# A change to a kernel

A Trainium2 kernel in raw Bass. Each change is traced through the code before it is run; then its result is given, and at the end why.

## The inputs

The reference program's inputs, by name, type and shape:

~~~text
L0_attn_x: float32 [4, 1024, 128]
L0_attn_W_qkv_v: float32 [32, 128]
L0_attn_W_qkv_u: float32 [384, 32]
L0_attn_W_o_v: float32 [32, 128]
L0_attn_W_o_u: float32 [128, 32]
L0_ffn_gate_w1: float32 [128, 128]
L0_ffn_gate_b1: float32 [128]
L0_ffn_gate_w2: float32 [8, 128]
L0_ffn_gate_b2: float32 [8]
L0_ffn_W1: float32 [512, 128]
L0_ffn_b1: float32 [512]
L0_ffn_W2: float32 [128, 512]
L0_ffn_b2: float32 [128]
L0_ffn_TW1: float32 [8, 512, 128]
L0_ffn_Tb1: float32 [8, 512]
L0_ffn_TW2: float32 [8, 128, 512]
L0_ffn_Tb2: float32 [8, 128]
L1_attn_Wq: float32 [128, 128]
L1_attn_Wk: float32 [128, 128]
L1_attn_Wv: float32 [128, 128]
L1_ffn_Wqkv: float32 [6, 128, 3072]
L1_ffn_q_scale: float32 [6, 64]
L1_ffn_k_scale: float32 [6, 64]
L1_ffn_Wo: float32 [6, 1024, 128]
L1_ffn_ln_g: float32 [6, 128]
L1_ffn_ln_b: float32 [6, 128]
L1_ffn_W1: float32 [6, 128, 682]
L1_ffn_b1: float32 [6, 682]
L1_ffn_W2: float32 [6, 341, 128]
L1_ffn_b2: float32 [6, 128]
~~~

## The kernel

This version passes the check below. Parts that the changes do not touch are left out, as marked.

~~~python
from contextlib import ExitStack
import concourse.bass as bass
import numpy as np
from concourse import mybir
F32 = mybir.dt.float32
BF16 = mybir.dt.bfloat16
ALU = mybir.AluOpType
ACT = mybir.ActivationFunctionType
AX_X = mybir.AxisListType.X
P = 128
BATCH, SEQ, DIM = 4, 1024, 128
TOKENS = BATCH * SEQ
TILES = TOKENS // P
TPB = SEQ // P
CH = 512
CHUNKS = TOKENS // CH
HEADS = 16
HD = DIM // HEADS
RANK = 32
FF, EXPERTS = 512, 8
DEPTH, DH, WIN = 6, 64, 32
INNER = HEADS * DH
# ... lines 23 to 25 left out
PARTS = 6
Q_PART = (0, 0, 1, 1, 0, 2)
K_PART = (0, 1, 0, 1, 2, 0)
KROWS = PARTS * HD
GH = 4
GROUPS = BATCH * HEADS // GH
SM_SCALE = 1.0 / float(np.sqrt(np.float32(HD)))
FIRST = 1
def ds(start, n):
    return bass.ds(start, n)
def semaphores(nc, ctx, tag):
# ... lines 37 to 40 left out
    def sem(name, start=FIRST):
        taken.append(nc.alloc_semaphore(f"{tag}_{name}"))
        if start:
            nc.sync.sem_inc(taken[-1], start)
        return taken[-1]
    ctx.callback(clear)
    return sem
# ... lines 48 to 65 left out
def build(nc, A, out_dram):
    with ExitStack() as whole:
        def keep(name, shape, dt=F32):
            return whole.enter_context(nc.sbuf_tensor(name, shape, dt))
# ... lines 70 to 74 left out
        q_parts = nc.dram_tensor("q_parts", [BATCH * P, PARTS, SEQ], BF16, kind="Internal").ap()
        k_parts = nc.dram_tensor("k_parts", [BATCH * P, PARTS, SEQ], BF16, kind="Internal").ap()
        with ExitStack() as ctx:
            loaded = semaphores(nc, ctx, "s0")("loaded", 0)
            with nc.Block() as block:
                @block.sync
                def _(sp):
# ... lines 82 to 85 left out
                def _(dve):
                    nc.vector.memset(ones[:, :], 1.0 / DIM)
                    nc.vector.memset(eps[:, :], EPS)
        with ExitStack() as ctx:
            vals = ctx.enter_context(nc.sbuf_tensor("a1_vals", [P, TILES, HEADS, HD + 1], F32))
# ... lines 91 to 95 left out
        with ExitStack() as ctx:
            vals = ctx.enter_context(nc.sbuf_tensor("a2_vals", [P, TILES, HEADS, HD + 1], F32))
# ... lines 98 to 101 left out
        XS = keep("XS", [P, BATCH * (SEQ + 1)])
        windowed(nc, A, XT, ident, ones, eps, XS)
        last_norm(nc, XT, XS, ones, eps, out_dram)
def project(nc, A, tag, XT, X0, vals, q_parts, k_parts, low_rank):
    with ExitStack() as ctx:
        def sb(name, shape, dt=F32):
            return ctx.enter_context(nc.sbuf_tensor(f"{tag}p_{name}", shape, dt))
        sem = semaphores(nc, ctx, f"{tag}p")
        KD = RANK if low_rank else DIM
        wdown = sb("wdown", [DIM, RANK])
        w = sb("w", [KD, 3 * DIM])
        src = sb("src", [KD, CH])
        part = sb("part", [P, 2, 3, CH], BF16)
# ... lines 115 to 117 left out
        p_v = ctx.enter_context(nc.psum_tensor(f"{tag}p_pv", [P, 4, DIM], F32))
        weights, down, src_ready = sem("weights", 0), sem("down"), sem("src_ready")
        projected, first, rest1 = sem("projected"), sem("first"), sem("rest1")
        second, third, v_ready, v_kept = sem("second"), sem("third"), sem("v_ready"), sem("v_kept")
        stored = [sem("q_stored", 0), sem("k_stored", 0)]
        with nc.Block() as block:
            @block.sync
            def _(sp):
# ... lines 126 to 132 left out
                for c in range(CHUNKS):
                    b, col = c // 2, c % 2 * CH
                    for s, (order, dst) in enumerate(((Q_PART, q_parts), (K_PART, k_parts))):
                        sp.wait_ge(third, 2 * c + s + 1 + FIRST)
                        for g, j in enumerate(order):
                            sp.dma_start(dst[b * P:(b + 1) * P, g, col:col + CH],
                                         part[:, s, j, :]).then_inc(stored[s], 16)
# ... lines 140 to 142 left out
            def _(pe):
                pe.wait_ge(weights, 32 if low_rank else 48)
                with pe.Fori(0, CHUNKS) as c:
# ... lines 146 to 151 left out
                    for s in range(2):
                        nc.tensor.matmul(p_qk[:, s, :], w[:, s * DIM:(s + 1) * DIM], src[:, :],
                                         start=True, stop=True).then_inc(projected, 1)
                    pe.wait_ge(v_kept, c + FIRST)
                    for t in range(4):
                        mm = nc.tensor.matmul(p_v[:, t, :], src[:, t * P:(t + 1) * P],
                                              w[:, 2 * DIM:3 * DIM], start=True, stop=True)
                    mm.then_inc(v_ready, 1)
            @block.scalar
            def _(act):
                with act.Fori(0, CHUNKS) as c:
                    if low_rank:
                        act.wait_ge(down, c + 1 + FIRST)
                        act.wait_ge(v_ready, c + FIRST)
                        nc.scalar.copy(src[:, :], p_src[0:RANK, :]).then_inc(src_ready, 1)
                    else:
                        act.wait_ge(v_ready, c + FIRST)
                        nc.scalar.copy(src[:, :], XT[:, ds(c * CH + X0, CH)]).then_inc(src_ready, 1)
                    act.wait_ge(v_ready, c + 1 + FIRST)
                    nc.scalar.copy(vals[:, ds(c * 4, 4), :, 0:HD],
                                   p_v[:, :, :].rearrange("p t (h d) -> p t h d", h=HEADS)).then_inc(v_kept, 1)
            @block.vector
            def _(dve):
                ones_col = vals[:, :, :, HD:HD + 1].rearrange("p t h o -> p (t h) o")
                nc.vector.memset(ones_col, 1.0)
                for c in range(CHUNKS):
                    for s in range(2):
                        n = 2 * c + s
                        dve.wait_ge(projected, n + 1 + FIRST)
                        if c:
                            dve.wait_ge(stored[s], c * PARTS * 16)
                        nc.vector.tensor_copy(part[:, s, 0, :], p_qk[:, s, :]).then_inc(first, 1)
                        dve.wait_ge(first, n + 1 + FIRST)
                        nc.vector.tensor_tensor(rest[:, s, 0, :], p_qk[:, s, :], part[:, s, 0, :],
                                                ALU.subtract).then_inc(rest1, 1)
                        dve.wait_ge(rest1, n + 1 + FIRST)
                        nc.vector.tensor_copy(part[:, s, 1, :], rest[:, s, 0, :]).then_inc(second, 1)
                        dve.wait_ge(second, n + 1 + FIRST)
# ... lines 190 to 204 stand in the diff
        mrow = sb("mrow", [GH * TPB, 3, P], BF16)
        mrest = sb("mrest", [GH * TPB, P])
        osum = sb("osum", [P, CH])
        rsum = sb("rsum", [P, 4 * GH, 1])
        cmask = sb("cmask", [P, 3, P])
        cmaskb = sb("cmaskb", [P, 3, P], BF16)
        p_s = ctx.enter_context(nc.psum_tensor(f"{tag}_ps", [P, PAIRED, 2, CH], F32))
        p_r = ctx.enter_context(nc.psum_tensor(f"{tag}_pr", [P, 3, CH], F32))
        p_o = ctx.enter_context(nc.psum_tensor(f"{tag}_po", [P, CH], F32))
        if causal:
            steps = [(hq, kt, max(0, kt * P - hq * CH)) for hq in range(2) for kt in range(4 * hq + 4)]
            chunks = [(h, qt, kc, min(CH, (qt + 1) * P - kc * CH)) for qt in range(TPB)
                      for h in range(GH) for kc in range(qt * P // CH + 1)]
        else:
            steps = [(hq, kt, 0) for hq in range(2) for kt in range(TPB)]
# ... lines 220 to 237 stand in the diff
                ring.append(("out", 1))
            if s == NS - 3:
                ring.append(("rows", 0))
        ring += [("none", 0)] * (-len(ring) % 3)
        at = {use: i for i, use in enumerate(ring)}
        def turned(use):
# ... lines 244 to 250 stand in the diff
        scores, exped, weighted = sem("scores"), sem("exped"), sem("weighted", FIRST + 1)
        o_kept, o_turned, o_inv, o_stored = sem("o_kept"), sem("o_turned"), sem("o_inv"), sem("o_stored")
        v_ready, cast, zeroed, ones_set = sem("v_ready"), sem("cast"), sem("zeroed"), sem("ones_set")
        with nc.Block() as block:
# ... lines 255 to 299 stand in the diff
                    h, qt, kc, width = chunks[k]
                    dve.wait_ge(maxima, g * NC + (k + 1) + FIRST)
                    nc.vector.reduce_max(mpart[:, h, qt, kc:kc + 1], p_r[:, at["chunk", k] % 3, 0:width],
                                         AX_X).then_inc(max_read, 1)
                def finish_maxima(g):
                    dve.wait_ge(max_read, (g + 1) * NC + FIRST)
                    nc.vector.tensor_reduce(mcol[:, :], mpart[:, :, :, :].rearrange("p h q c -> p (h q) c"),
                                            AX_X, ALU.max).then_inc(m_all, 1)
                    dve.wait_ge(m_turned, g + 1 + FIRST)
                    rows = rows_bank()
                    nc.vector.tensor_copy(mrow[:, 0, :], rows).then_inc(m_lead, 1)
                    dve.wait_ge(m_lead, g + 1 + FIRST)
                    nc.vector.tensor_tensor(mrest[:, :], rows, mrow[:, 0, :], ALU.subtract).then_inc(m_left, 1)
                    dve.wait_ge(m_left, g + 1 + FIRST)
                    nc.vector.tensor_copy(mrow[:, 1, :], mrest[:, :]).then_inc(m_mid, 1)
                    dve.wait_ge(m_mid, g + 1 + FIRST)
                    nc.vector.tensor_tensor(mrow[:, 2, :], mrest[:, :], mrow[:, 1, :],
                                            ALU.subtract).then_inc(m_split, 1)
                def normalise(u, half, pos):
                    dve.wait_ge(o_turned, u + 2 + FIRST)
                    nc.vector.reciprocal(rsum[:, :, :],
                                         turned(("out", 1 - half))[:, :, :, HD:HD + 1].rearrange("p a h o -> p (a h) o")).then_inc(o_inv, 1)
                    dve.wait_ge(o_inv, u + 2 + FIRST)
                    tile, head = pos
                    dst = attn[:, ds(tile + 4 * half, 4), ds(head * HD, GH * HD)]
                    nc.vector.tensor_tensor(
                        dst.rearrange("p a (h d) -> p a h d", h=GH),
                        turned(("out", 1 - half))[:, :, :, 0:HD],
                        rsum[:, :, :].rearrange("p (a h) o -> p a h o", a=4).broadcast_to([P, 4, GH, HD]),
# ... lines 329 to 349 stand in the diff
                pe.wait_ge(cast, 1 + FIRST)
                pe.wait_ge(ones_set, 1 + FIRST)
                def bank_free(use, g):
                    i = at[use] - 3
                    while ring[i][0] == "none" or g is None and ring[i][0] == "out":
                        i -= 3
                    what, k = ring[i]
                    before = i < 0
                    if g is None:
                        if not before and what == "chunk":
                            pe.wait_ge(max_read, k + 1 + FIRST)
                    elif what == "chunk":
                        pe.wait_ge(max_read, (g if before else g + 1) * NC + k + 1 + FIRST)
                    elif what == "out":
# ... lines 364 to 375 stand in the diff
                    mm.then_inc(maxima, 1)
                def turn_maxima(g):
# ... lines 378 to 412 stand in the diff
                    bank_free(use, g)
                    dst = turned(use)
                    for t in range(4):
# ... lines 416 to 473 stand in the diff
                dst = turned(use)
                for t in range(4):
                    mm = nc.tensor.transpose(dst[:, t, :, :].rearrange("p h d -> p (h d)"),
                                             osum[:, t * P:(t + 1) * P], ident[:, :])
                mm.then_inc(o_turned, 1)
            @block.scalar
            def _(act):
                def rows_of(par, g):
                    act.wait_ge(m_split, g + 1 + FIRST)
                    for j in range(3):
                        r = KROWS + j
                        act.dma_start(QS[r:r + 1, par, :, :].rearrange("p h t -> p (h t)")
                                      .rearrange("p (r c) -> p r c", c=P),
                                      mrow[:, j, :]).then_inc(m_stored, 16)
                def keep_out(u, before):
# ... lines 489 to 514 stand in the diff
    with ExitStack() as ctx:
        def sb(name, shape, dt=F32):
            return ctx.enter_context(nc.sbuf_tensor(f"{tag}f_{name}", shape, dt))
        sem = semaphores(nc, ctx, f"{tag}f")
        stage = sb("stage", [P, CH])
        turned = sb("turned", [P, CH])
        low = sb("low", [RANK, CH])
        wdown = sb("wdown", [DIM, RANK])
        wup = sb("wup", [RANK, DIM])
        resid, sq, sd = sb("resid", [P, CH]), sb("sq", [P, CH]), sb("sd", [P, CH])
        p_t = ctx.enter_context(nc.psum_tensor(f"{tag}f_pt", [P, CH], F32))
        p_low = ctx.enter_context(nc.psum_tensor(f"{tag}f_plow", [P, CH], F32))
        p_y = ctx.enter_context(nc.psum_tensor(f"{tag}f_py", [P, CH], F32))
        stat = ctx.enter_context(nc.psum_tensor(f"{tag}f_stat", [P, 2, CH], F32))
        ln = {k: sem(f"ln_{k}") for k in ("resid", "mean", "sq", "var", "sd", "inv", "cent", "out")}
        weights, staged, t_done, t_kept, low_done, low_kept, y_done = (
            sem("weights", 0), sem("staged"), sem("t_done"), sem("t_kept"), sem("low_done"), sem("low_kept"),
            sem("y_done"))
        with nc.Block() as block:
            if low_rank:
                @block.sync
                def _(sp):
# ... lines 537 to 539 left out
            def _(pe):
                if low_rank:
                    pe.wait_ge(weights, 32)
                with pe.Fori(0, CHUNKS) as c:
                    pe.wait_ge(staged, c + 1 + FIRST)
                    pe.wait_ge(ln["resid"], c + FIRST)
                    for t in range(4):
                        mm = nc.tensor.transpose(p_t[:, t * P:(t + 1) * P], stage[:, t * P:(t + 1) * P],
                                                 ident[:, :])
                    mm.then_inc(t_done, 1)
# ... lines 550 to 558 left out
            def _(act):
                with act.Fori(0, CHUNKS) as c:
                    if low_rank:
                        act.wait_ge(t_done, c + 1 + FIRST)
                        nc.scalar.copy(turned[:, :], p_t[:, :]).then_inc(t_kept, 1)
                        act.wait_ge(low_done, c + 1 + FIRST)
                        nc.scalar.copy(low[:, :], p_low[0:RANK, :]).then_inc(low_kept, 1)
                    layer_norm_act(nc, act, stat, sd, eps, ln, c)
            @block.vector
            def _(dve):
                with dve.Fori(0, CHUNKS) as c:
# ... lines 570 to 578 left out
def expert_ffn(nc, A, XT, X0, ones, eps):
    WC = 2 * FF + FF // P + 1
    B1, B2 = 2 * FF, 2 * FF + FF // P
    with ExitStack() as ctx:
        def sb(name, shape, dt=F32):
            return ctx.enter_context(nc.sbuf_tensor(f"ffn_{name}", shape, dt))
        sem = semaphores(nc, ctx, "ffn")
# ... lines 586 to 592 left out
        xb = sb("xb", [P, SEQ])
# ... lines 594 to 603 left out
        p_y = ctx.enter_context(nc.psum_tensor("ffn_py", [P, CH], F32))
        stat = ctx.enter_context(nc.psum_tensor("ffn_stat", [P, 2, CH], F32))
        ln = {k: sem(f"ln_{k}") for k in ("resid", "mean", "sq", "var", "sd", "inv", "cent", "out")}
        weights, x_in, h_done, h_sum, h_tot, h_mean, g_done, gated, merged_s = (
            sem("weights", 0), sem("x_in"), sem("h_done"), sem("h_sum"), sem("h_tot"), sem("h_mean"),
            sem("g_done"), sem("gated"), sem("merged"))
        u_done, u_kept, y_done = sem("u_done"), sem("u_kept"), sem("y_done")
        with nc.Block() as block:
            @block.sync
            def _(sp):
# ... lines 614 to 618 left out
            def _(pe):
                pe.wait_ge(weights, 96)
                with pe.Fori(0, BATCH) as b:
# ... lines 622 to 633 left out
                    for half in range(2):
# ... lines 635 to 645 left out
                        for f in range(4):
                            mm = nc.tensor.matmul(p_y[:, :], merged[:, FF + f * P:FF + (f + 1) * P],
                                                  u[:, f, :], start=f == 0, stop=f == 3)
                        mm.then_inc(y_done, 1)
                        layer_norm_pe(nc, pe, stat, ones, resid, sq, ln, b * 2 + half)
            @block.scalar
            def _(act):
                act.wait_ge(weights, 96)
                with act.Fori(0, BATCH) as b:
# ... lines 655 to 668 left out
            def _(dve):
                dve.wait_ge(weights, 96)
                with dve.Fori(0, BATCH) as b:
                    dve.wait_ge(u_done, b * 8 + FIRST)
                    nc.vector.tensor_copy(xb[:, :], XT[:, ds(b * SEQ + X0, SEQ)]).then_inc(x_in, 1)
# ... lines 674 to 676 left out
                    nc.vector.tensor_scalar(hmean[:, :], ones[:, :], htot[:, 0:1], float(DIM) / SEQ, ALU.mult,
# ... lines 678 to 688 left out
                    for half in range(2):
# ... lines 690 to 694 left out
                        layer_norm_dve(nc, dve, stat, resid, sq, sd, XT[:, ds(b * SEQ + (X0 + half * CH), CH)],
                                       ln, b * 2 + half)
def windowed(nc, A, XT, ident, ones, eps, XS):
    PAIR = 2 * P
    PPL = TOKENS // PAIR
    PPB = SEQ // PAIR
    PAIRS = DEPTH * PPL
    BCOLS = SEQ + 1
    KCH = [(0, P), (P, 2 * P), (2 * P, DI)]
    QH = 4
    with ExitStack() as ctx:
        def sb(name, shape, dt=F32):
            return ctx.enter_context(nc.sbuf_tensor(f"w_{name}", shape, dt))
        sem = semaphores(nc, ctx, "w")
# ... lines 709 to 716 left out
        rot = sb("rot", [P, 4, SEQ])
# ... lines 718 to 747 left out
        probs = sb("probs", [P, 4, 2, QH, 2 * WIN])
        probsT = sb("probsT", [P, 4, 2, QH, 2, WIN])
        V = sb("V", [P, 2, INNER])
# ... lines 751 to 760 left out
        p_r = [ctx.enter_context(nc.psum_tensor(f"w_pr{j}", [P, 2, PAIR], F32)) for j in range(3)]
        p_c = ctx.enter_context(nc.psum_tensor("w_pc", [P, 2, PAIR], F32))
        UNIT_BANK = (p_r[2], p_r[0], p_r[1], p_r[2], p_r[0], p_r[1], p_r[2], p_r[0])
        N2_BANK = p_r[1]
        T_BANK = p_r[2]
        F_BANK = (p_r[0], p_r[1], p_r[2])
        RK_BANK = (p_r[0], p_r[1], p_r[2], p_r[0])
        V_BANK = (p_r[1], p_r[2], p_r[0], p_r[1])
# ... lines 769 to 777 left out
        LOADS = ("consts", "wk", "wq", "wv", "wo", "w1", "w2", "vecs", "vcarry", "vshift")
        S = {k: sem(k, 0) for k in LOADS}
        S.update({k: sem(k) for k in (
# ... lines 781 to 784 left out
            *(f"{k}{j}" for k in ("rk", "kt") for j in range(4)),
# ... lines 786 to 788 left out
        S["x2"] = sem("x2", FIRST + PPL)
        def col(m):
            return m % PPL * PAIR + m % PPL // PPB
        with nc.Block() as block:
            @block.sync
            def _(sp):
                sp.dma_start(rot[:, :, :], A["c_rot"]).then_inc(S["consts"], 16)
                sp.dma_start(ksum[:, :, :], A["c_wmask"]).then_inc(S["consts"], 16)
                sp.dma_start(qT[:, 0:4, :], A["c_headcast"]).then_inc(S["consts"], 16)
                sp.dma_start(headsum[:, :, :], A["c_headsum"]).then_inc(S["consts"], 16)
                for dst, name in ((notfirst, "c_notfirst"), (center, "c_center"), (scales, "w_scales")):
                    sp.dma_start(dst[:, :], A[name]).then_inc(S["consts"], 16)
# ... lines 801 to 813 left out
                def carry_v(m):
                    sp.wait_ge(S["valued"], m + FIRST)
                    sp.dma_start(Vp[0:WIN, 0, :], V[P - WIN:P, 1, :]).then_inc(S["vcarry"], 16)
                def shift_v(m):
                    sp.wait_ge(S["vk1"], m + 1 + FIRST)
                    sp.dma_start(Vp[WIN:P, 0, :], V[0:P - WIN, 0, :]).then_inc(S["vshift"], 16)
                    sp.dma_start(Vp[0:WIN, 1, :], V[P - WIN:P, 0, :]).then_inc(S["vshift"], 16)
                    sp.wait_ge(S["vk3"], m + 1 + FIRST)
                    sp.dma_start(Vp[WIN:P, 1, :], V[0:P - WIN, 1, :]).then_inc(S["vshift"], 16)
                load_k(0), load_q(0), load_v(0), load_o(0), load_1(0), load_2(0)
                sp.wait_ge(S["cleared"], 1 + FIRST)
                for l in range(DEPTH):
# ... lines 826 to 838 left out
                    with sp.Fori(0, PPL - 3) as i:
# ... lines 840 to 852 left out
            def _(pool):
                for tile in (V, Vp):
# ... lines 855 to 858 left out
                pool.wait_ge(S["consts"], 7 * 16)
                def table(tab, a, m, done):
                    lo = m % PPB * PAIR
                    at = m // PPL * 4 + 2 * a
                    nc.gpsimd.tensor_tensor(
                        tab[:, :, :], rot[:, 2 * a:2 * a + 2, ds(lo, PAIR)],
                        scales[:, ds(at, 2)].unsqueeze(2).broadcast_to([P, 2, PAIR]), ALU.mult).then_inc(S[done], 1)
# ... lines 866 to 896 left out
                def scale_probs(g, m):
                    pool.wait_ge(S[f"rden{g}"], m + 1 + FIRST)
                    p = probs[:, g, :, :, :].rearrange("p t c j -> p (t c) j")
# ... lines 900 to 925 left out
                with nc.Fori(0, PAIRS - 4, engines=bass.OrderedEngineSet([pool.engine]), hint_back_edge=True) as i:
# ... lines 927 to 931 left out
            def _(pe):
                def unit(u, m):
# ... lines 934 to 944 left out
                    for j in range(2):
                        f = (u % 4 * 2 + j) * P
                        mm = nc.tensor.matmul(UNIT_BANK[u][:, j, :], w[:, f:f + P], XS[:, ds(col(m), PAIR)],
                                              start=True, stop=True)
                    mm.then_inc(S[f"unit{u}"], 1)
                def norms(m):
                    pe.wait_ge(S["sq7"], m + 1 + FIRST)
                    for a in (1, 0):
                        for j in range(2):
                            for c in range(QH):
                                u = 4 * (1 - a) + 2 * j + c // 2
                                mm = nc.tensor.matmul(N2_BANK[32 * c:32 * c + 32, a, :], headsum[:, j, :],
                                                      sq[:, u, c % 2, :], start=j == 0, stop=j == 1,
                                                      skip_group_check=True)
                    mm.then_inc(S["n2"], 1)
                def turn_norms(m):
                    pe.wait_ge(S["n2c"], m + 1 + FIRST)
                    pe.wait_ge(S["sq6"], m + 1 + FIRST)
                    for a in range(2):
                        for t in range(2):
                            mm = nc.tensor.transpose(T_BANK[:, a, t * P:(t + 1) * P], n2[:, a, t * P:(t + 1) * P],
                                                     ident[:, :])
                    mm.then_inc(S["nturned"], 1)
                def turn_back(m, after_ffn):
# ... lines 969 to 972 left out
                    for t in range(2):
                        mm = nc.tensor.transpose(p_c[:, 0, t * P:(t + 1) * P],
                                                 three[:, t, :, :].rearrange("p a h -> p (a h)"), ident[:, :])
                    mm.then_inc(S["kturned"], 1)
                def spread_norms(m, after_ffn):
                    pe.wait_ge(S["rkb"], m + 1 + FIRST)
                    for k in range(4):
# ... lines 980 to 985 left out
                        for j in range(2):
                            mm = nc.tensor.matmul(RK_BANK[k][:, j, :], headcast[:, 2 * k + j, :],
                                                  rkb[:, :], start=True, stop=True)
                        mm.then_inc(S[f"rk{k}"], 1)
# ... lines 990 to 1000 left out
                def scores(m):
# ... lines 1002 to 1009 left out
                    for c in range(QH):
                        for gl in range(2):
                            b = 4 * gl + c
                            for t in range(2):
                                for w in range(4):
                                    q0 = t * P + w * WIN
                                    for e in range(2):
                                        r = slice(64 * e, 64 * e + 64)
                                        mm = nc.tensor.matmul(
# ... lines 1019 to 1021 left out
                def values(m):
                    pe.wait_ge(S["vshift"], m * 48 + 48)
                    pe.wait_ge(S["ex3"], m + 1 + FIRST)
                    for gl in range(2):
                        pe.wait_ge(S[f"pt{gl}"], m + 1 + FIRST)
                        pe.wait_ge(S[f"pt{2 + gl}"], m + 1 + FIRST)
                        for c in range(QH):
                            b = 4 * gl + c
                            for t in range(2):
                                for blk in range(2):
                                    for e in range(2):
                                        f = (2 * b + e) * DH
                                        for w in range(4):
                                            r = slice(32 * w, 32 * w + 32)
                                            mm = nc.tensor.matmul(
# ... lines 1037 to 1041 left out
                def mix(m, has_next):
# ... lines 1043 to 1047 left out
                    for p in range(HEADS // 2):
                        mm = nc.tensor.matmul(p_c[:, 0, :], wo[:, p, :], oT[:, p, :, :].rearrange("p t q -> p (t q)"),
# ... lines 1050 to 1058 left out
                def ffn_in(m, late, attend):
                    pe.wait_ge(S["w1"], m // PPL * 16 + 16)
                    pe.wait_ge(S["xn"], m + 1 + FIRST)
                    for what, k, bank, at in FFN:
# ... lines 1063 to 1071 left out
                        mm = nc.tensor.matmul(F_BANK[bank][0:hi - lo, at, :], w1[:, off + lo:off + hi],
# ... lines 1073 to 1075 left out
                def ffn_out(m, late):
# ... lines 1077 to 1080 left out
                    for k, (lo, hi) in enumerate(KCH):
                        mm = nc.tensor.matmul(p_c[:, 1, :], w2[0:hi - lo, k, :], hid[0:hi - lo, k, :],
# ... lines 1083 to 1131 left out
            def _(act):
# ... lines 1133 to 1138 left out
                def exps(g, t, m):
# ... lines 1140 to 1142 left out
                    for c in range(QH):
                        op = nc.scalar.activation(probs[:, g, t, c, :], s_of(g)[:, t, c, :], ACT.Exp,
                                                  bias=nm[:, g, t, c:c + 1],
                                                  scale=scale_of(g)[:, t, c:c + 1])
# ... lines 1147 to 1178 left out
                def keep_out(m):
                    act.wait_ge(S["valued"], m + 1 + FIRST)
                    act.wait_ge(S["y"], m + FIRST)
                    for w in range(4):
                        op = nc.scalar.copy(oT[:, :, :, w * WIN:(w + 1) * WIN], o_of(w))
                    op.then_inc(S["ok"], 1)
# ... lines 1185 to 1443 left out
def last_norm(nc, XT, XS, ones, eps, out_dram):
    with ExitStack() as ctx:
        def sb(name, shape, dt=F32):
            return ctx.enter_context(nc.sbuf_tensor(f"last_{name}", shape, dt))
        sem = semaphores(nc, ctx, "last")
# ... lines 1449 to 1485 left out
    before = np.where(c[None, :] < r[:, None], f32(-1e30), f32(0))
# ... lines 1487 to 1511 left out
    scale = (base[None, :] ** power[:, None]).astype(f32)
# ... lines 1513 to 1515 left out
    place = np.arange(P) % DH
# ... lines 1517 to 1537 left out
    place = np.arange(P) % DH
# ... lines 1539 to 1578 left out
~~~

## The check

Each version is built for the chip and then run in the instruction-level simulator with its race detector on. The run must end, and the outputs must be finite and agree with the reference within bounds. A version can fail by a data race, a semaphore race, a deadlock, NaN or inf, wrong values, a read of memory that it has not written, or a refusal by the build. The simulator fills memory that was never written with NaN and refuses most reads of bytes that still belong to an earlier tile. The race detector takes semaphore waits and drains, with what follows from them, as order. Queue order serves between TensorE's matmuls and transposes, except in the row-tile case below; on another engine it does not order a compute instruction's write after an earlier compute instruction's read, whatever the distance. It also counts as data races, when nothing orders them, two engines on one PSUM bank and 32-partition quadrant, reads included; two matmuls from different row tiles of one tiling mode into one bank and quadrant; and two Pool instructions in which different Q7 cores both read or both write the same 16 partitions, the cores being counted from each operand's start partition. A wait on an engine's compute instruction covers its earlier compute instructions. Most reads of SBUF or PSUM bytes last written under another tensor's name are refused, padding included.

## Change 1, to the kernel above

~~~diff
--- before.py
+++ after.py
@@ -190,15 +190,15 @@
                         nc.vector.tensor_tensor(part[:, s, 2, :], rest[:, s, 0, :], part[:, s, 1, :],
                                                 ALU.subtract).then_inc(third, 1)
 def attention(nc, A, tag, vals, attn, q_parts, k_parts, ident, causal):
-    PAIRED = 2
+    PAIRED, BUFS = 2, 3
     with ExitStack() as ctx:
         def sb(name, shape, dt=F32):
             return ctx.enter_context(nc.sbuf_tensor(f"{tag}_{name}", shape, dt))
         sem = semaphores(nc, ctx, f"{tag}")
-        QS = sb("QS", [P, 2, GH, SEQ], BF16)
-        KS = sb("KS", [P, 2, GH, SEQ], BF16)
-        KZ = sb("KZ", [P, 2, GH, SEQ], BF16)
-        V = [sb(f"V{i}", [P, TPB, GH, 32]) for i in range(2)]
+        QS = sb("QS", [P, BUFS, GH, SEQ], BF16)
+        KS = sb("KS", [P, BUFS, GH, SEQ], BF16)
+        norows = sb("norows", [3, GH, SEQ], BF16)
+        V = [sb(f"V{i}", [P, TPB, GH, 32]) for i in range(BUFS)]
         probs = sb("probs", [P, 2, GH, CH])
         mpart = sb("mpart", [P, GH, TPB, 2])
         mcol = sb("mcol", [P, GH * TPB])
@@ -220,18 +220,19 @@
             chunks = [(h, qt, kc, CH) for qt in range(TPB) for h in range(GH) for kc in range(2)]
         NS, NC = len(steps), len(chunks)
         ends = [s for s in range(NS) if s == NS - 1 or steps[s + 1][0] != steps[s][0]]
-        room = [CH - c0 for _, _, c0 in steps[:NS - 3]]
+        turn_steps = [NS - 2, NS - 1, *range(NS - 2)]
+        room = [CH - steps[s][2] for s in turn_steps[:NS - 1]]
         need = [width + 64 for *_, width in chunks]
-        first_chunk, done, k = [0], 0, 0
-        for s in range(NS - 3):
-            while k < NC and (done + need[k] / 2) * sum(room) <= sum(need) * sum(room[:s + 1]):
+        share, done, k = {}, 0, 0
+        for i, s in enumerate(turn_steps):
+            first = k
+            while k < NC and i < NS - 1 and (done + need[k] / 2) * sum(room) <= sum(need) * sum(room[:i + 1]):
                 done += need[k]
                 k += 1
-            first_chunk.append(k if s < NS - 4 else NC)
-        first_chunk += [NC] * 3
+            share[s] = range(first, k if i != NS - 2 else NC)
         ring = []
-        for s in range(NS):
-            ring += [("chunk", k) for k in range(first_chunk[s], first_chunk[s + 1])]
+        for s in turn_steps:
+            ring += [("chunk", k) for k in share[s]]
             if s == 1:
                 ring.append(("out", 0))
             if s == ends[0] + 1:
@@ -244,7 +245,8 @@
             return p_r[:, at[use] % 3, :].rearrange("p (a h d) -> p a h d", a=4, h=GH)
         def rows_bank():
             return p_r[0:GH * TPB, at["rows", 0] % 3, 0:P]
-        operands, consts, m_stored = sem("operands", 0), sem("consts", 0), sem("m_stored", 0)
+        operands = [sem(f"operands{b}", 0) for b in range(BUFS)]
+        consts, m_stored = sem("consts", 0), sem("m_stored", 0)
         maxima, max_read = sem("maxima"), sem("max_read")
         m_all, m_turned, m_lead, m_left, m_mid, m_split = (
             sem("m_all"), sem("m_turned"), sem("m_lead"), sem("m_left"), sem("m_mid"), sem("m_split"))
@@ -255,45 +257,47 @@
             @block.sync
             def _(sp):
                 sp.dma_start(cmask[:, :, :], A["c_causal"]).then_inc(consts, 16)
-                sp.wait_ge(zeroed, 5 + FIRST)
+                sp.wait_ge(zeroed, 4 + FIRST)
                 qg = q_parts.rearrange("(g h d) j t -> g (d j) h t", h=GH, d=HD)
                 kg = k_parts.rearrange("(g h d) j t -> g (d j) h t", h=GH, d=HD)
-                def load(g, par):
-                    for h in range(GH):
-                        sp.dma_start(QS[0:KROWS, par, h, :], qg[g, :, h, :]).then_inc(operands, 16)
-                        sp.dma_start(KZ[0:KROWS, par, h, :], kg[g, :, h, :]).then_inc(operands, 16)
-                        sp.dma_start(KS[0:KROWS, par, h, :], kg[g, :, h, :]).then_inc(operands, 16)
-                load(0, 0)
-                load(1, 1)
-                for g in range(2, GROUPS + 1):
-                    sp.wait_ge(scores, 2 * NS * (g - 1) + FIRST)
-                    load(g % GROUPS, g % 2)
+                def load(g, b):
+                    sp.dma_start(QS[0:KROWS, b, :, :], qg[g, :, :, :]).then_inc(operands[b], 16)
+                    sp.dma_start(KS[0:KROWS, b, :, :], kg[g, :, :, :]).then_inc(operands[b], 16)
+                    sp.dma_start(QS[KROWS:KROWS + 3, b, :, :], norows[:, :, :]).then_inc(operands[b], 16)
+                for g in range(BUFS):
+                    load(g, g)
+                for g in range(BUFS, GROUPS + 1):
+                    sp.wait_ge(scores, 2 * NS * (g - BUFS + 1) + FIRST)
+                    load(g % GROUPS, g % BUFS)
             @block.gpsimd
             def _(pool):
-                def copy(g, par):
+                def copy(g, b):
                     src = vals[:, ds(g // 4 * TPB, TPB), ds(g % 4 * GH, GH), :]
-                    nc.gpsimd.tensor_copy(V[par][:, :, :, 0:HD + 1], src).then_inc(v_ready, 1)
+                    nc.gpsimd.tensor_copy(V[b][:, :, :, 0:HD + 1], src).then_inc(v_ready, 1)
                 nc.gpsimd.memset(KS[:, :, :, :], 0.0).then_inc(zeroed, 1)
-                nc.gpsimd.memset(V[0][:, :, :, :], 0.0).then_inc(v_ready, 1)
-                nc.gpsimd.memset(V[1][:, :, :, :], 0.0).then_inc(v_ready, 1)
-                pool.wait_ge(v_ready, 2 + FIRST)
-                copy(0, 0)
-                copy(1, 1)
-                with pool.Fori(0, GROUPS // 2 - 1) as i:
-                    for par in range(2):
-                        g = i * 2 + par
+                for b in range(BUFS):
+                    nc.gpsimd.memset(V[b][:, :, :, :], 0.0).then_inc(v_ready, 1)
+                pool.wait_ge(v_ready, BUFS + FIRST)
+                for b in range(BUFS):
+                    copy(b, b)
+                with pool.Fori(0, GROUPS // BUFS - 1) as i:
+                    for b in range(BUFS):
+                        g = i * BUFS + b
                         pool.wait_ge(weighted, (g + 1) * NS + 1 + FIRST)
-                        copy(g + 2, par)
+                        copy(g + BUFS, b)
+                for g in range(GROUPS // BUFS * BUFS - BUFS, GROUPS - BUFS):
+                    pool.wait_ge(weighted, (g + 1) * NS + 1 + FIRST)
+                    copy(g + BUFS, g % BUFS)
             @block.vector
             def _(dve):
                 nc.vector.memset(QS[:, :, :, :], 0.0).then_inc(zeroed, 1)
-                nc.vector.memset(KZ[:, :, :, :], 0.0).then_inc(zeroed, 1)
+                nc.vector.memset(norows[:, :, :], 0.0)
                 nc.vector.memset(mpart[:, :, :, :], NEG).then_inc(zeroed, 1)
                 nc.vector.memset(osum[:, :], 1.0)
                 nc.vector.memset(p_o[:, :], 1.0).then_inc(ones_set, 1)
+                dve.wait_ge(zeroed, 3 + FIRST)
+                nc.vector.memset(KS[32:64, :, :, :], -1.0).then_inc(zeroed, 1)
                 dve.wait_ge(zeroed, 4 + FIRST)
-                nc.vector.memset(KS[32:64, :, :, :], -1.0).then_inc(zeroed, 1)
-                dve.wait_ge(zeroed, 5 + FIRST)
                 dve.wait_ge(consts, 16)
                 nc.vector.tensor_copy(cmaskb[:, :, :], cmask[:, :, :]).then_inc(cast, 1)
                 def half_max(k, g):
@@ -329,21 +333,28 @@
                         ALU.mult).then_inc(o_stored, 1)
                 def place(g):
                     return g // 4 * TPB, g % 4 * GH
+                def step(s, g, v):
+                    if s == 2:
+                        normalise(g * 2 - 1, 1, place((g + (GROUPS - 1)) % GROUPS))
+                    if s == ends[0] + 2:
+                        normalise(g * 2, 0, place(g))
+                    for k in share[s]:
+                        half_max(k, v + 1)
+                    if s == NS - 3:
+                        finish_maxima(v + 1)
                 for k in range(NC):
                     half_max(k, 0)
                 finish_maxima(0)
-                with dve.Fori(0, GROUPS // 2) as i:
-                    for par in range(2):
-                        g = i * 2 + par
-                        for s in range(NS):
-                            if s == 2:
-                                normalise(g * 2 - 1, 1, place((g + (GROUPS - 1)) % GROUPS))
-                            if s == ends[0] + 2:
-                                normalise(g * 2, 0, place(g))
-                            for k in range(first_chunk[s], first_chunk[s + 1]):
-                                half_max(k, g + 1)
-                            if s == NS - 3:
-                                finish_maxima(g + 1)
+                for s in (NS - 2, NS - 1):
+                    for k in share[s]:
+                        half_max(k, 1)
+                for s in range(NS - 2):
+                    step(s, 0, 0)
+                with dve.Fori(0, (GROUPS - 1) // BUFS) as i:
+                    for b in range(BUFS):
+                        v = i * BUFS + (b + 1)
+                        for s in turn_steps:
+                            step(s, v - 1 if s >= NS - 2 else v, v)
                 normalise(GROUPS * 2 - 1, 1, place(GROUPS - 1))
             @block.tensor
             def _(pe):
@@ -364,12 +375,12 @@
                         pe.wait_ge(o_stored, g * 2 + k + 1 + FIRST)
                     else:
                         pe.wait_ge(m_split, g + 1 + FIRST)
-                def max_chunk(k, par):
+                def max_chunk(k, b):
                     h, qt, kc, width = chunks[k]
                     bank = at["chunk", k] % 3
                     diag = causal and kc * CH + width == (qt + 1) * P
-                    mm = nc.tensor.matmul(p_r[:, bank, 0:width], QS[:, par, h, qt * P:(qt + 1) * P],
-                                          KZ[:, par, h, kc * CH:kc * CH + width], start=True, stop=True)
+                    mm = nc.tensor.matmul(p_r[:, bank, 0:width], QS[:, b, h, qt * P:(qt + 1) * P],
+                                          KS[:, b, h, kc * CH:kc * CH + width], start=True, stop=True)
                     if diag:
                         mm = nc.tensor.matmul(p_r[:, bank, width - P:width], cmaskb[:, 0, :],
                                               cmaskb[:, 1, :], start=False, stop=True, skip_group_check=True)
@@ -378,35 +389,32 @@
                     pe.wait_ge(m_all, g + 1 + FIRST)
                     bank_free(("rows", 0), g - 1)
                     nc.tensor.transpose(rows_bank(), mcol[:, :], ident[:, :]).then_inc(m_turned, 1)
-                def score(s, g, par, pair):
+                def score(s, g, b, pair):
                     hq, kt, c0 = steps[s]
                     q0 = hq * CH + c0
                     diag = causal and kt * P >= hq * CH
                     for e in range(2):
                         h = 2 * pair + e
-                        mm = nc.tensor.matmul(p_s[:, pair, e, c0:CH], KS[:, par, h, kt * P:(kt + 1) * P],
-                                              QS[:, par, h, q0:(hq + 1) * CH], start=True, stop=True)
+                        mm = nc.tensor.matmul(p_s[:, pair, e, c0:CH], KS[:, b, h, kt * P:(kt + 1) * P],
+                                              QS[:, b, h, q0:(hq + 1) * CH], start=True, stop=True)
                     if diag:
                         for e in range(2):
                             mm = nc.tensor.matmul(p_s[:, pair, e, c0:c0 + P], cmaskb[:, 0, :],
                                                   cmaskb[:, 2, :], start=False, stop=True,
                                                   skip_group_check=True)
                     mm.then_inc(scores, 1)
-                def next_score(s, g, par, pair):
+                def next_score(s, g, b, pair):
                     if s < NS - 1:
-                        score(s + 1, g, par, pair)
+                        score(s + 1, g, b, pair)
                     else:
-                        score(0, g + 1, 1 - par, pair)
-                def weigh(s, g, par, part, parts):
+                        score(0, g + 1, (b + 1) % BUFS, pair)
+                def weigh(s, b):
                     hq, kt, c0 = steps[s]
-                    width = (CH - c0) // parts
-                    cols = slice(c0 + part * width, c0 + (part + 1) * width)
                     for h in range(GH):
-                        mm = nc.tensor.matmul(p_o[32 * h:32 * h + 32, cols], V[par][:, kt, h, :],
-                                              probs[:, s % 2, h, cols], start=kt == 0 and part == 0, stop=s in ends,
+                        mm = nc.tensor.matmul(p_o[32 * h:32 * h + 32, c0:CH], V[b][:, kt, h, :],
+                                              probs[:, s % 2, h, c0:CH], start=kt == 0, stop=s in ends,
                                               skip_group_check=True)
-                    if part == parts - 1:
-                        mm.then_inc(weighted, 1)
+                    mm.then_inc(weighted, 1)
                 def turn_out(u, which, g):
                     pe.wait_ge(o_kept, u + 2 + FIRST)
                     use = ("out", which)
@@ -416,58 +424,73 @@
                         mm = nc.tensor.transpose(dst[:, t, :, :].rearrange("p h d -> p (h d)"),
                                                  osum[:, t * P:(t + 1) * P], ident[:, :])
                     mm.then_inc(o_turned, 1)
-                pe.wait_ge(operands, 2 * 3 * GH * 16)
+                def step(s, g, b, v, vb, loads):
+                    hq, kt, c0 = steps[s]
+                    todo = list(share[s])
+                    pe.wait_ge(exped, g * (2 * NS) + (2 * s + 1) + FIRST)
+                    if s == NS - 2:
+                        pe.wait_ge(operands[vb], loads * 48)
+                    if s == NS - 1:
+                        pe.wait_ge(m_stored, (g + 2) * 48)
+                    for k in todo[0:2]:
+                        bank_free(("chunk", k), v)
+                    next_score(s, g, b, 0)
+                    for k in todo[0:2]:
+                        max_chunk(k, vb)
+                    pe.wait_ge(exped, g * (2 * NS) + 2 * s + 2 + FIRST)
+                    if s == 0:
+                        pe.wait_ge(v_ready, g + (BUFS + 1) + FIRST)
+                    if kt == 0:
+                        pe.wait_ge(o_kept, g * 2 + hq + FIRST)
+                    for k in todo[2:3]:
+                        bank_free(("chunk", k), v)
+                    next_score(s, g, b, 1)
+                    for k in todo[2:3]:
+                        max_chunk(k, vb)
+                    weigh(s, b)
+                    for k in todo[3:]:
+                        bank_free(("chunk", k), v)
+                        max_chunk(k, vb)
+                    if s == 1:
+                        turn_out(g * 2 - 1, 0, g)
+                    if s == ends[0] + 1:
+                        turn_out(g * 2, 1, g)
+                    if s == NS - 3:
+                        turn_maxima(v + 1)
+                pe.wait_ge(operands[0], 48)
                 for k in range(NC):
                     bank_free(("chunk", k), None)
                     max_chunk(k, 0)
                 pe.wait_ge(m_all, 1 + FIRST)
                 bank_free(("rows", 0), None)
                 nc.tensor.transpose(rows_bank(), mcol[:, :], ident[:, :]).then_inc(m_turned, 1)
+                pe.wait_ge(operands[1], 48)
+                for s in (NS - 2, NS - 1):
+                    for k in share[s]:
+                        bank_free(("chunk", k), 0)
+                        max_chunk(k, 1)
                 pe.wait_ge(m_stored, 48)
                 for pair in range(PAIRED):
                     score(0, 0, 0, pair)
-                with nc.Fori(0, GROUPS // 2, engines=bass.OrderedEngineSet([pe.engine]), hint_back_edge=True) as i:
-                    for par in range(2):
-                        g = i * 2 + par
-                        for s in range(NS):
-                            hq, kt, c0 = steps[s]
-                            todo = list(range(first_chunk[s], first_chunk[s + 1]))
-                            parts = 2 if c0 == 0 else 1
-                            pe.wait_ge(exped, g * (2 * NS) + (2 * s + 1) + FIRST)
-                            if s == 0:
-                                pe.wait_ge(operands, (g + 2) * (3 * GH * 16))
-                            if s == NS - 1:
-                                pe.wait_ge(m_stored, (g + 2) * 48)
-                            for k in todo[0:2]:
-                                bank_free(("chunk", k), g)
-                            next_score(s, g, par, 0)
-                            for k in todo[0:2]:
-                                max_chunk(k, 1 - par)
-                            pe.wait_ge(exped, g * (2 * NS) + 2 * s + 2 + FIRST)
-                            if s == 0:
-                                pe.wait_ge(v_ready, g + 3 + FIRST)
-                            if kt == 0:
-                                pe.wait_ge(o_kept, g * 2 + hq + FIRST)
-                            for k in todo[2:3]:
-                                bank_free(("chunk", k), g)
-                            next_score(s, g, par, 1)
-                            for k in todo[2:3]:
-                                max_chunk(k, 1 - par)
-                            weigh(s, g, par, 0, parts)
-                            for k in todo[3:4]:
-                                bank_free(("chunk", k), g)
-                                max_chunk(k, 1 - par)
-                            if parts == 2:
-                                weigh(s, g, par, 1, parts)
-                            for k in todo[4:]:
-                                bank_free(("chunk", k), g)
-                                max_chunk(k, 1 - par)
-                            if s == 1:
-                                turn_out(g * 2 - 1, 0, g)
-                            if s == ends[0] + 1:
-                                turn_out(g * 2, 1, g)
-                            if s == NS - 3:
-                                turn_maxima(g + 1)
+                for s in range(NS - 2):
+                    step(s, 0, 0, 0, 1, 1)
+                with nc.Fori(0, (GROUPS - 1) // BUFS, engines=bass.OrderedEngineSet([pe.engine]),
+                             hint_back_edge=True) as i:
+                    for b in range(BUFS):
+                        v = i * BUFS + (b + 1)
+                        for s in turn_steps:
+                            if s >= NS - 2:
+                                step(s, v - 1, b, v, (b + 2) % BUFS, i + (1 + (b + 2) // BUFS))
+                            else:
+                                step(s, v, (b + 1) % BUFS, v, (b + 2) % BUFS, None)
+                for s in (NS - 2, NS - 1):
+                    kt = steps[s][1]
+                    g = GROUPS - 1
+                    pe.wait_ge(exped, g * (2 * NS) + 2 * s + 2 + FIRST)
+                    if s < NS - 1:
+                        for pair in range(PAIRED):
+                            next_score(s, g, g % BUFS, pair)
+                    weigh(s, g % BUFS)
                 pe.wait_ge(o_kept, GROUPS * 2 + 1 + FIRST)
                 use = ("out", 0)
                 pe.wait_ge(m_split, GROUPS + 1 + FIRST)
@@ -489,26 +512,29 @@
                     act.wait_ge(weighted, before + 1 + FIRST)
                     act.wait_ge(o_turned, u + 1 + FIRST)
                     nc.scalar.copy(osum[:, :], p_o[:, :]).then_inc(o_kept, 1)
+                def step(s, g, b):
+                    hq, kt, c0 = steps[s]
+                    if s == NS - 2:
+                        rows_of((b + 1) % BUFS, g + 1)
+                    for pair in range(PAIRED):
+                        if pair == 1 and s == 0:
+                            keep_out(g * 2 - 1, g * NS)
+                        if pair == 1 and s == ends[0] + 1:
+                            keep_out(g * 2, g * NS + ends[0] + 1)
+                        act.wait_ge(scores, g * (2 * NS) + 2 * s + pair + 1 + FIRST)
+                        if pair == 0:
+                            act.wait_ge(weighted, g * NS + s + FIRST)
+                        nc.scalar.activation(probs[:, s % 2, 2 * pair:2 * pair + 2, c0:CH],
+                                             p_s[:, pair, :, c0:CH], ACT.Exp,
+                                             scale=SM_SCALE).then_inc(exped, 1)
                 act.wait_ge(ones_set, 1 + FIRST)
                 rows_of(0, 0)
-                with act.Fori(0, GROUPS // 2) as i:
-                    for par in range(2):
-                        g = i * 2 + par
+                for s in range(NS):
+                    step(s, 0, 0)
+                with act.Fori(0, (GROUPS - 1) // BUFS) as i:
+                    for b in range(BUFS):
                         for s in range(NS):
-                            hq, kt, c0 = steps[s]
-                            if s == NS - 2:
-                                rows_of(1 - par, g + 1)
-                            for pair in range(PAIRED):
-                                if pair == 1 and s == 0:
-                                    keep_out(g * 2 - 1, g * NS)
-                                if pair == 1 and s == ends[0] + 1:
-                                    keep_out(g * 2, g * NS + ends[0] + 1)
-                                act.wait_ge(scores, g * (2 * NS) + 2 * s + pair + 1 + FIRST)
-                                if pair == 0:
-                                    act.wait_ge(weighted, g * NS + s + FIRST)
-                                nc.scalar.activation(probs[:, s % 2, 2 * pair:2 * pair + 2, c0:CH],
-                                                     p_s[:, pair, :, c0:CH], ACT.Exp,
-                                                     scale=SM_SCALE).then_inc(exped, 1)
+                            step(s, i * BUFS + (b + 1), (b + 1) % BUFS)
                 keep_out(GROUPS * 2 - 1, GROUPS * NS)
                 act.wait_ge(m_stored, (GROUPS + 1) * 48)
 def finish(nc, A, tag, XT, X0, attn, ident, ones, eps, low_rank):
~~~

### Trace

1. Hunks in order.
   - `PAIRED, BUFS = 2, 3`: QS, KS and V go to three buffers, KZ goes away, and `norows` [3, GH, SEQ] is new.
   - `turn_steps`, `share` and `ring`: the maxima of a group now start in steps NS-2 and NS-1 of the group before the previous boundary. The p_r bank assignment changes.
   - `operands` becomes three semaphores.
   - sync: three DMAs per load, 17 loads. gpsimd: three memsets of V, copies by threes. vector: `zeroed` counts shift, `norows` is cleared, loop peeled.
   - tensor: `max_chunk` reads KS, `weigh` is one piece, `step` is peeled, loop of five trips, new tail.
   - scalar: `step`, with group 0 peeled.

2. Contents of the operands. KROWS = 6*8 = 48. KS is zeroed, then `KS[32:64]` is set to -1, and loads cover rows 0..47, so rows 48..63 stay -1. QS rows 51..127 stay 0. Do the -1 rows spoil the maxima, now that KZ is gone? Only through QS rows 48..50, and `load` writes `norows` there for every group. `rows_of` later puts the split maxima there for the scores. The product during maxima is 0, so the values hold.

3. Start-up. `zeroed` gets: Pool KS 1, DVE QS 1, mpart 1, then KS[32:64] 1 after `wait_ge(zeroed, 3 + FIRST)`. The `norows` memset has no increment, but it stands before the mpart memset on DVE, and a wait on that one covers it. SP waits for 4 + FIRST, which is the full count. No partial sum of increments can meet either wait. `norows` is written in all the bytes that the DMA reads.

4. Load DMAs. `qg[g, :, :, :]` is 48 x 4 x 1024: strides of j = SEQ and d = 6*SEQ merge to one dimension of 48. The destination keeps partitions in dim 0. Runs are 2 KiB, so about 192 descriptors, far below the limit. DMA to partitions 48..50 is legal.

5. Loads by number. Buffer 0 takes g = 0,3,...,15; buffer 1 takes 1,...,13,16; buffer 2 takes 2,...,14. PE waits `loads * 48` at s = NS-2 of group v-1 for group v+1. For v=1: operands[2], 48. For v=2, b=1: operands[0], i+(1+1)=2, 96, that is load(3). For v=15, i=4, b=2: operands[1], 4+(1+1)=6, 288, the sixth load, g=16. Each load issues three DMAs, all 48 counted. Can a later load fill an earlier count? Load g waits for `2 * NS * (g - 2) + FIRST` scores, all of group g-3, whose PE stream had already passed the wait for that load. No.

6. Is that wait also reachable? At NS-2 of group v-1 PE needs load v+1, which needs 2*NS*(v-1) scores. The last score of group v-2 was issued in group v-2's own step NS-2. No cycle.

7. QS rows: who orders `norows` against `rows_of`? ACT waits m_split, which follows max_read, maxima, and PE's operands wait, so the zeros landed and every max matmul read them. In the other direction, PE waits `m_stored, (g + 2) * 48` before scoring group g+1, and the reload waits for those scores. Both directions are ordered by semaphores, as the Trainium skill's DMA page demands of dependent DMAs.

8. Shares, causal: NS=12, NC=48, turn_steps 10,11,0..9. Needs total 21504, rooms 4224. Cumulative k: step 10 gives 6, 11 gives 8, 0 gives 13, 1 gives 17, 2 gives 20, 3 gives 22, 4 gives 28. At i=10 (s=8) the condition is always true, so k=48; s=9 has an empty share. Non-causal: NS=16, NC=64, about four per step, same closing. Ring lengths are 51, and 67 padded to 69.

9. `bank_free` in the new ring. Before-uses lie among the last entries: chunks, rows, none. `out` never appears there, so its wait `g * 2 + k + 1` always concerns the current v. Is g right when chunks belong to steps of group v-1? The call passes v: current chunks use (v+1)*NC, earlier ones v*NC, and half_max counts `(v + 1) * NC`. Rows before: m_split v+1, completed by finish_maxima(v). In the prefix with g=0, chunk 0's previous user is group 0's tail or rows; m_split 1 suits.

10. DVE order. mpart is rewritten for group v+2 right after finish_maxima(v+1). The reduce that reads mpart increments m_all; PE waits it before the transpose; DVE waits m_turned. The write after the read is ordered. mrow is rewritten after m_turned, which lies behind PE's m_stored wait. rsum: reciprocal for out 1 must follow the multiply for out 0; the third entry after out 0 is the third chunk of step 2 (k=19), whose bank_free waits o_stored before turn_out in step 4. That path stands; after out 1 a chunk of step 5 does the same.

11. Progress of PE and DVE. normalise runs at the start of DVE step 2, PE's turn_out closes step 1, and the first chunk that needs o_stored comes in PE step 2. PE turn_maxima at NS-3 waits m_all, all chunks being issued. ACT at NS-2 waits m_split, PE then waits exped. No cycle appears.

12. PE groups and buffers. v-1 = 3i+b uses b; v uses (b+1)%3; v+1 uses (b+2)%3. The fifteen trips cover v=1..15. ACT covers group 0 and 1..15 with v%3. In `weigh`, p_o's start at kt==0 has c0=0, so it covers the full bank width. The pending keep_out copy precedes the pair-1 exp on ACT, and PE waits exped 2s+2 before weighing.

13. V. PE waits v_ready g+4: three memsets plus g+1 copies. Pool trips 0..3 make copies 3..14, and the tail g=12 makes copy 15 into V[0]. Each waits for (g+1)*NS weighs, with `weighted` starting at FIRST+1. Total 16 copies, and the last PE demand is 19+FIRST, met.

14. Tail. s=NS-2 waits both exps, scores NS-1 for both pairs, weighs; s=NS-1 waits both exps and weighs. Score total is 16*2*NS, the highest ACT demand. score(0, 16) is gone and nobody waits on it. m_split reaches 17, m_stored 17*48 is waited by ACT. In the final transpose, m_split 17 covers earlier chunk reads and normalise(30).

15. Space: QS and KS add 8 KiB each, KZ frees 16, norows 8, V 4, so growth is 12 KiB. The attention tensors come to about 90 KiB beside vals 18, attn and XT; other kept tensors are left out, but the margin looks wide. The clear callback is in left-out lines.

16. Weighing: no fault found. The riskiest new access is the max matmul on KS with its -1 rows, closed by the `norows` DMA in `load` and PE's `operands[vb], loads * 48`. Residual risk lies in unseen limits of registers or semaphores. The forecast is a pass.

Verdict before the run: it passes the check (chance of passing: 88 in 100).

### Result

The version passed the check. It also gave the right result on a Trainium2 chip.

## Why change 1 passed

A near version failed with a semaphore race:

~~~text
SemaphoreRace: PE (I-1945) waits for semaphore $100 a1_operands >= 48, which can be met by SP (I-471) (incremented it to 16), SP (I-472) (incremented it to 32), SP (I-473) (incremented it to 48) and also by SP (I-477) (incremented it to 112), SP (I-478) (incremented it to 128), SP (I-479) (incremented it to 144): on hardware the wait may pass after either.
~~~

From that version to this one:

~~~diff
--- before.py
+++ after.py
@@ -246,5 +246,6 @@
         def rows_bank():
             return p_r[0:GH * TPB, at["rows", 0] % 3, 0:P]
-        operands, consts, m_stored = sem("operands", 0), sem("consts", 0), sem("m_stored", 0)
+        operands = [sem(f"operands{b}", 0) for b in range(BUFS)]
+        consts, m_stored = sem("consts", 0), sem("m_stored", 0)
         maxima, max_read = sem("maxima"), sem("max_read")
         m_all, m_turned, m_lead, m_left, m_mid, m_split = (
@@ -261,7 +262,7 @@
                 kg = k_parts.rearrange("(g h d) j t -> g (d j) h t", h=GH, d=HD)
                 def load(g, b):
-                    sp.dma_start(QS[0:KROWS, b, :, :], qg[g, :, :, :]).then_inc(operands, 16)
-                    sp.dma_start(KS[0:KROWS, b, :, :], kg[g, :, :, :]).then_inc(operands, 16)
-                    sp.dma_start(QS[KROWS:KROWS + 3, b, :, :], norows[:, :, :]).then_inc(operands, 16)
+                    sp.dma_start(QS[0:KROWS, b, :, :], qg[g, :, :, :]).then_inc(operands[b], 16)
+                    sp.dma_start(KS[0:KROWS, b, :, :], kg[g, :, :, :]).then_inc(operands[b], 16)
+                    sp.dma_start(QS[KROWS:KROWS + 3, b, :, :], norows[:, :, :]).then_inc(operands[b], 16)
                 for g in range(BUFS):
                     load(g, g)
@@ -424,10 +425,10 @@
                                                  osum[:, t * P:(t + 1) * P], ident[:, :])
                     mm.then_inc(o_turned, 1)
-                def step(s, g, b, v, vb):
+                def step(s, g, b, v, vb, loads):
                     hq, kt, c0 = steps[s]
                     todo = list(share[s])
                     pe.wait_ge(exped, g * (2 * NS) + (2 * s + 1) + FIRST)
                     if s == NS - 2:
-                        pe.wait_ge(operands, (v + 2) * 48)
+                        pe.wait_ge(operands[vb], loads * 48)
                     if s == NS - 1:
                         pe.wait_ge(m_stored, (g + 2) * 48)
@@ -457,5 +458,5 @@
                     if s == NS - 3:
                         turn_maxima(v + 1)
-                pe.wait_ge(operands, 48)
+                pe.wait_ge(operands[0], 48)
                 for k in range(NC):
                     bank_free(("chunk", k), None)
@@ -464,5 +465,5 @@
                 bank_free(("rows", 0), None)
                 nc.tensor.transpose(rows_bank(), mcol[:, :], ident[:, :]).then_inc(m_turned, 1)
-                pe.wait_ge(operands, 2 * 48)
+                pe.wait_ge(operands[1], 48)
                 for s in (NS - 2, NS - 1):
                     for k in share[s]:
@@ -473,5 +474,5 @@
                     score(0, 0, 0, pair)
                 for s in range(NS - 2):
-                    step(s, 0, 0, 0, 1)
+                    step(s, 0, 0, 0, 1, 1)
                 with nc.Fori(0, (GROUPS - 1) // BUFS, engines=bass.OrderedEngineSet([pe.engine]),
                              hint_back_edge=True) as i:
@@ -480,7 +481,7 @@
                         for s in turn_steps:
                             if s >= NS - 2:
-                                step(s, v - 1, b, v, (b + 2) % BUFS)
+                                step(s, v - 1, b, v, (b + 2) % BUFS, i + (1 + (b + 2) // BUFS))
                             else:
-                                step(s, v, (b + 1) % BUFS, v, (b + 2) % BUFS)
+                                step(s, v, (b + 1) % BUFS, v, (b + 2) % BUFS, None)
                 for s in (NS - 2, NS - 1):
                     kt = steps[s][1]
~~~

The easiest place to break was the load hand-off. Three loads are now issued at the start with no wait between them, and each finishes as three DMAs of 16.

The near version counted them all on one `operands`. Its message says PE's wait for 48 can be met by I-471 to I-473 (16, 32, 48) and also by I-477 to I-479 (112, 128, 144). Likely these are `load(0, 0)` and `load(2, 2)`, and the wait is `pe.wait_ge(operands, 48)` before group 0's maxima. With increments from several loads mixed, 48 does not prove that group 0's QS, KS and zero rows have landed.

The rule is in the message and in the Trainium skill's DMA page: DMAs in flight that share a semaphore can fill each other's count. The page's advice is one semaphore per in-flight slot.

`operands = [sem(f"operands{b}", 0) for b in range(BUFS)]` gives each buffer its own. Within one buffer, load g follows load g-3 only after `sp.wait_ge(scores, 2 * NS * (g - BUFS + 1) + FIRST)`. Those scores include group g-3's, which PE issues after its wait for load g-3. The counts match too: `i + (1 + (b + 2) // BUFS)` gives 1 for buffer 2 at v=1, 2 for buffer 0 at v=2, and 6 for buffer 1 at v=15.

The trace in hindsight. Step 5 decided it: it asked whether a later load can fill an earlier count and closed that with the scores wait. Steps 6 and 7 support it. Step 12 is false in "The fifteen trips": the PE loop has (16 - 1) // 3 = 5 trips of three bodies, fifteen bodies in all, covering v=1..15. These numbers hold on recount: shares 6, 8, 13, 17, 20, 22, 28, rings of 51 and 69, 17 loads, 16 copies and 12 KiB of growth. Step 15 left the space total open, and step 16 the unseen limits of registers and semaphores. The build and both runs settle those for this version. The clear callback that step 15 could not see passed as well.

To carry over. When buffering deepens so that several DMA loads are in flight and a wait counts only some of them, check that each slot has its own completion semaphore, and that the next load into a slot is ordered after the consumer's wait for the previous one, or after the increments that this wait counts.
